# A change to a kernel

A Trainium2 kernel in raw Bass. Each change is traced through the code before it is run; then its result is given, and at the end why.

## The inputs

From the reference program:

~~~python
kernel_name = 'mk_sandwich_d1_jaxref_r4_37f604'
~~~

The reference program's inputs, by name, type and shape:

~~~text
L0_attn_x: float32 [4, 2048, 256]
L0_ffn_wqkv: float32 [2, 256, 1536]
L0_ffn_q_scale: float32 [2, 64]
L0_ffn_k_scale: float32 [2, 64]
L0_ffn_wo: float32 [2, 512, 256]
L0_ffn_ln_g: float32 [2, 256]
L0_ffn_ln_b: float32 [2, 256]
L0_ffn_w1: float32 [2, 256, 1364]
L0_ffn_b1: float32 [2, 1364]
L0_ffn_w2: float32 [2, 682, 256]
L0_ffn_b2: float32 [2, 256]
~~~

## The kernel

This version passes the check below. Parts that the changes do not touch are left out, as marked.

~~~python
from contextlib import ExitStack
import numpy as np
import concourse.bass as bass
import concourse.mybir as mybir
F32, F32R = mybir.dt.float32, mybir.dt.float32r
F16, BF16, I32 = mybir.dt.float16, mybir.dt.bfloat16, mybir.dt.int32
ALU = mybir.AluOpType
ACT = mybir.ActivationFunctionType
AX = mybir.AxisListType
RED_MAX = bass.bass_isa.ReduceOp.max
ds = bass.ds
P = 128
B, S, D = 4, 2048, 256
KD = D // P
WPB = S // P
NW = B * WPB
LAYERS, HEADS, DH = 2, 8, 64
INNER = HEADS * DH
HP = HEADS // 2
HID = int(D * 4 * 2 / 3)
HC = -(-HID // P)
HPAD = HC * P
EPS = 1e-5
QK_SCALE = 8.0
MASKED, ABOVE_ALL = 1e30, 3e38
EVEN_MASK, ODD_MASK = 3, 4
XS_SCALE = 2.0 ** 9
W1_TOP = 2.0 ** 13
NT = LAYERS * NW
BLOCKS_PER_BATCH = WPB + 1
STREAM_BLOCKS = NT + NT // WPB
SLOTS = 4
LAST_SLOT = NT + 5
FILL_GROUPS = 2
PARTS = ((0, 0), (0, 1), (1, 0))
HALVINGS = DH.bit_length() - 1
W1_BANKS = (0, 1, 6, 3, 4, 5)
def wait(eng, sem, count):
    if not (isinstance(count, int) and count <= 0):
        eng.wait_ge(sem, count)
def wait_apart(eng, sem, count, passed):
    if not (isinstance(count, int) and count <= 0):
        eng.wait_ge(sem, count)
        eng.sem_inc(passed, 1)
def stream_block(t):
    return t + t // WPB + 1
def phase_a(nc, x_in, ident_in, x2_dram, xs_dram, xp_dram):
# ... lines 48 to 58 left out
    with ExitStack() as ctx:
        def sb(name, shape, dt=F32):
            return ctx.enter_context(nc.sbuf_tensor("a_" + name, shape, dt))
        def sem(name):
            return ctx.enter_context(nc.semaphore("a_" + name))
# ... lines 64 to 68 left out
        E = sb("E", [P, 2, WPB, S], F16)
# ... lines 70 to 89 left out
        ps = ctx.enter_context(nc.psum_tensor("a_ps", [P, 8, 512], F32))
# ... lines 91 to 158 left out
            def norm(g):
                pool.wait_ge(varn_ready, g + 1)
                nc.gpsimd.tensor_tensor(rstd_n[:], var_n[:], mhalf[:, 0:1], ALU.pow).then_inc(rstdn_ready, 1)
            def low_part(n, u):
                pool.wait_ge(xn_hi, n + 1)
                nc.gpsimd.tensor_tensor(xn_hl[:, u, 1, :], xn[:, ds(n % WPB, 1), :], xn_hl[:, u, 0, :], ALU.subtract).then_inc(xn_lo, 1)
# ... lines 165 to 181 left out
                def norms(i, u, more):
                    g = b * WPB + i
                    pool.wait_ge(varc_ready, g + 1)
                    nc.gpsimd.tensor_tensor(pow_c[:], var_c[:], mhalf[:, 0:1], ALU.pow).then_inc(powc, 1)
                    pool.wait_ge(powc, g + 1)
                    nc.gpsimd.tensor_tensor(rstd_c[:], pow_c[:], unscale[:], ALU.mult).then_inc(rstdc_ready, 1)
                    if more:
                        norm(g + 1)
                    pool.wait_ge(varx_ready, g + 1)
                    nc.gpsimd.tensor_tensor(rstd_x[:], var_x[:], mhalf[:, 0:1], ALU.pow).then_inc(rstdx_ready, 1)
                    if more:
                        low_part(g + 1 + WPB, 1 - u)
# ... lines 194 to 201 left out
        def _(dve):
            dve.wait_ge(consts_in, 16)
            nc.vector.tensor_copy(ident[:], ident_f[:]).then_inc(consts, 1)
            def prep_stats(g):
                tile = xn[:, ds(g % WPB, 1), :]
                nc.vector.bn_stats(st_n[:], tile).then_inc(stn, 1)
                wait_apart(dve, stn, g + 1, passed_dve)
                nc.vector.bn_aggr(mv_n[:], st_n[:]).then_inc(mvn, 1)
                dve.wait_ge(mvn, g + 1)
                nc.vector.tensor_scalar(var_n[:], mv_n[:, 1:2], EPS, None, ALU.add).then_inc(varn_ready, 1)
            def normalise(n, u, mean, rstd):
                tile = xn[:, ds(n % WPB, 1), :]
                nc.vector.tensor_scalar(tile, tile, mean, rstd, ALU.subtract, ALU.mult).then_inc(xn_ready, 1)
                dve.wait_ge(xn_ready, n + 1)
                wait(dve, trans_done, n - 1)
                nc.vector.tensor_scalar(xn_hl[:, u, 0, :], tile, 1.0, None, ALU.mult).then_inc(xn_hi, 1)
# ... lines 218 to 228 left out
            with dve.Fori(0, B) as b:
                def row_max(j):
                    g = b * WPB + j
                    u = j % 2
                    for part in range(2):
                        dve.wait_ge(scores_done, 2 * g + part + 1)
                        banks = ds(chunks * u + part * (chunks - 1), 1 if part else chunks - 1)
                        nc.vector.tensor_reduce(negmax_part[:, ds(u, 1), part], ps[:, banks, :].rearrange("p c n -> p (c n)"),
                                                AX.X, ALU.max, negate=True).then_inc(part_max, 1)
                    dve.wait_ge(part_max, 2 * g + 2)
                    nc.vector.tensor_tensor(negmax[:, ds(u, 1)], negmax_part[:, ds(u, 1), 0], negmax_part[:, ds(u, 1), 1], ALU.min).then_inc(max_ready, 1)
                def low_part(j):
                    g = b * WPB + j
                    u = j % 2
                    dve.wait_ge(e_full, e_full_start + 2 * g + 2)
                    nc.vector.tensor_scalar(colsum_s[:, ds(u, 1)], colsum[:, ds(u, 1), 0], colsum[:, ds(u, 1), 1], 1.0 / XS_SCALE,
                                            ALU.add, ALU.mult).then_inc(sum_scaled, 1)
                    nc.vector.tensor_tensor(E[:, 1, ds(j, 1), :], e32[:], E[:, 0, ds(j, 1), :], ALU.subtract).then_inc(e_lo, 1)
                    dve.wait_ge(sum_scaled, g + 1)
                    dve.wait_ge(xs_full, xs_full_start + g - 1)
                    nc.vector.reciprocal(inv_sum[:, ds(u, 1)], colsum_s[:, ds(u, 1)]).then_inc(inv_ready, 1)
# ... lines 250 to 254 left out
                def next_stats(i):
                    g = b * WPB + i
                    if isinstance(i, int) and i % (WPB // loads) == 0:
                        wait_apart(dve, x_loaded, x_loaded_start + 16 * (b * loads + i // (WPB // loads) + 1), passed_dve)
                    prep_stats(g)
                def next_norm(i, u):
                    g = b * WPB + i
                    dve.wait_ge(rstdn_ready, g + 1)
                    normalise(g + WPB, u, mv_n[:, 0:1], rstd_n[:])
                def finish(i, bank, more):
# ... lines 265 to 290 left out
                    dve.wait_ge(xo_out[u], 16 * (g // 2) + 16)
                    nc.vector.tensor_scalar(xo[:, u, :], x2[:, u, :], mv_x[:, 0:1], rstd_x[:], ALU.subtract, ALU.mult).then_inc(xo_ready, 1)
                next_stats(0)
                next_norm(0, 0)
# ... lines 295 to 302 left out
        def _(act):
            def keep_transposed(n, u):
                act.wait_ge(trans_done, n + 1)
                nc.scalar.copy(xnT[:, :, :, ds((n % WPB) * P, P)], ps_tr[u]).then_inc(xnT_ready, 1)
            with act.Fori(0, WPB // 2) as h:
                for u in range(2):
                    keep_transposed(2 * h + u, u)
            with act.Fori(0, B) as b:
                with act.Fori(0, WPB // 2) as h:
                    for u in range(2):
# ... lines 313 to 315 left out
                        act.wait_ge(max_ready, g + 1)
                        nc.scalar.activation(E[:, 0, ds(j, 1), :], scores, ACT.Exp, bias=negmax[:, u:u + 1]).then_inc(e_hi, 1)
                        act.wait_ge(e_lo, e_lo_start + g)
                        for half in range(2):
# ... lines 320 to 326 left out
        def _(pe):
            def transposes(n, u):
                pe.wait_ge(xn_lo, n + 1)
                wait(pe, xnT_ready, n - 1)
                for part in range(2):
                    for k in range(KD):
                        last = nc.tensor.transpose(ps_tr[u][:, part, k, :], xn_hl[:, u, part, k * P:(k + 1) * P], ident[:])
                last.then_inc(trans_done, 1)
            pe.wait_ge(consts, 1)
            for n in range(2):
# ... lines 337 to 340 left out
            with pe.Fori(0, B) as b:
                with pe.Fori(0, WPB // 2) as h:
                    for u in range(2):
                        g = b * WPB + 2 * h + u
                        rows = ds((2 * h + u) * P, P)
                        for n in range(chunks):
# ... lines 347 to 353 left out
                            if n >= chunks - 2:
                                last.then_inc(scores_done, 1)
                def products(i, bank, j):
                    for a, c in ((0, 0), (0, 1), (1, 0)):
                        last = nc.tensor.matmul(ps[:, bank, 0:D], E[:, a, j, ds(i * P, P)], xs[:, c, j, :],
                                                start=(j == 0 and a == 0 and c == 0), stop=(j == WPB - 1 and a == 1))
                    if j == WPB - 1:
                        last.then_inc(ctx_done, 1)
                def context(i, bank):
                    pe.wait_ge(ctx_free, b * WPB + i + 1)
                    for j in range(WPB):
                        products(i, bank, j)
# ... lines 366 to 385 left out
def in_range(t):
    return not isinstance(t, int) or 0 <= t < NT
def slots(eng, run):
    per_layer = NW // SLOTS
    done = 0
    for l in range(LAYERS):
        first = l * per_layer + FILL_GROUPS
        end = min((l + 1) * per_layer, NT // SLOTS - 1)
        for s in range(done, first * SLOTS):
            run(s, s % SLOTS, s // 2, lambda t: t // NW)
        with eng.Fori(first, end) as i:
            for r in range(SLOTS):
                run(SLOTS * i + r, r, SLOTS // 2 * i + r // 2, lambda t: l)
        done = end * SLOTS
    for s in range(done, LAST_SLOT + 1):
        run(s, s % SLOTS, s // 2, lambda t: t // NW)
def phase_b(nc, w, consts, x2_dram, xs_dram, xp_dram, rot_dram, out):
# ... lines 403 to 409 left out
    HALF = D // 2
    with ExitStack() as keep:
        def sb(name, shape, dt=F32):
            return keep.enter_context(nc.sbuf_tensor("b_" + name, shape, dt))
# ... lines 414 to 424 left out
        ps = keep.enter_context(nc.psum_tensor("b_ps", [P, 8, 512], F32))
        with ExitStack() as ctx:
            def sb(name, shape, dt=F32):
                return ctx.enter_context(nc.sbuf_tensor("p_" + name, shape, dt))
            def sem(name):
                return ctx.enter_context(nc.semaphore("p_" + name))
# ... lines 431 to 449 left out
            def _(sp):
                sp.dma_start(wqkv_f[:].rearrange("p l k n -> p (l k) n"), w["wqkv"].rearrange("l (k p) n -> p (l k) n", p=P)).then_inc(loaded_qkv, 16)
                sp.wait_ge(cleared, 3)
                for l in range(LAYERS):
                    for half in range(2):
                        sp.dma_start(w1_f[:, l, :, half * HPAD:half * HPAD + HID],
                                     w["w1"][l, :, half * HID:(half + 1) * HID].rearrange("(k p) n -> p k n", p=P)).then_inc(loaded_w1, 16)
                        b1_half = w["b1"][l, half * HID:(half + 1) * HID]
                        sp.dma_start(b1_f[:, l, half, 0:full], b1_half[0:full * P].rearrange("(c p) -> p c", p=P), allow_slow_non_contiguous=True).then_inc(loaded_w1, 16)
                        sp.dma_start(b1_f[0:rest, l, half, full:HC], b1_half[full * P:HID].rearrange("(p c) -> p c", c=1), allow_slow_non_contiguous=True).then_inc(loaded_w1, 16)
                    sp.dma_start(w2[:, l, 0:full, :], w["w2"][l, 0:full * P, :].rearrange("(c p) d -> p c d", p=P)).then_inc(loaded_w1, 16)
                sp.dma_start(b2[:], w["b2"].partition_broadcast(P)).then_inc(loaded_wo, 16)
                sp.dma_start(lg[:], w["ln_g"].rearrange("l (k p) -> p l k", p=P), allow_slow_non_contiguous=True).then_inc(loaded, 16)
                sp.dma_start(lb[:], w["ln_b"].rearrange("l (k p) -> p l k", p=P), allow_slow_non_contiguous=True).then_inc(loaded, 16)
                sp.dma_start(w2[0:rest, :, full, :], w["w2"][:, full * P:HID, :].rearrange("l p d -> p l d")).then_inc(loaded, 16)
                sp.dma_start(ident_f[:], consts["ident"]).then_inc(loaded, 16)
# ... lines 466 to 469 left out
                for n, name in enumerate(("q_scale", "k_scale")):
                    half = DH // 2
                    sp.dma_start(head_scale[:, n, 0], w[name].partition_broadcast(P)).then_inc(loaded_rot, 16)
                    sp.dma_start(head_scale[:, n, 1, :, 0:half], w[name][:, half:DH].partition_broadcast(P)).then_inc(loaded_rot, 16)
                    sp.dma_start(head_scale[:, n, 1, :, half:DH], w[name][:, 0:half].partition_broadcast(P)).then_inc(loaded_rot, 16)
                sp.dma_start(wo_f[:].rearrange("p l h d -> p (l h) d"), w["wo"].rearrange("l (h p) d -> p (l h) d", p=P)).then_inc(loaded_wo, 16)
                sp.wait_ge(loaded_wo, 32)
# ... lines 477 to 481 left out
            def _(pool):
                nc.gpsimd.memset(w1_f[:, :, :, HID:HPAD], 0.0).then_inc(cleared, 1)
                nc.gpsimd.memset(w1_f[:, :, :, HPAD + HID:2 * HPAD], 0.0)
                nc.gpsimd.memset(b1_f[:, :, :, full:HC], 0.0).then_inc(cleared, 1)
                nc.gpsimd.memset(w2[:, :, full, :], 0.0).then_inc(cleared, 1)
                nc.gpsimd.memset(mhalf[:], -0.5).then_inc(cleared, 1)
                pool.wait_ge(cleared, 4)
                pool.wait_ge(top_ready, LAYERS)
                nc.gpsimd.partition_all_reduce(top_all[:], top[:], P, RED_MAX).then_inc(top_shared, 1)
                pool.wait_ge(top_shared, 1)
            @block.tensor
            def _(pe):
                pe.wait_ge(loaded_w1, 16 * DMAS_W1)
                pe.wait_ge(loaded, 16 * DMAS)
                pe.wait_ge(cleared, 4)
                for l in range(LAYERS):
                    for c in range(2 * HC):
                        for k in range(KD):
                            last = nc.tensor.matmul(ps[:, l, c:c + 1], w1_f[:, l, k, c * P:(c + 1) * P], lb[:, l, k:k + 1], start=(k == 0), stop=(k == KD - 1))
                last.then_inc(bias_done, 1)
            @block.scalar
            def _(act):
                act.wait_ge(loaded_qkv, 16)
                for l in range(LAYERS):
                    nc.scalar.copy(wqkv[:, l, 0], wqkv_f[:, l]).then_inc(qkv_hi, 1)
                act.wait_ge(loaded_wo, 32)
                for l in range(LAYERS):
                    nc.scalar.copy(wo[:, l, 0], wo_f[:, l]).then_inc(wo_hi, 1)
            @block.vector
            def _(dve):
# ... lines 512 to 519 left out
                for l in range(LAYERS):
                    nc.vector.tensor_reduce(top[:, l:l + 1], w1_f[:, l].rearrange("p k n -> p (k n)"), AX.X, ALU.max, apply_absolute_value=True).then_inc(top_ready, 1)
                for l in range(LAYERS):
                    dve.wait_ge(qkv_hi, l + 1)
# ... lines 524 to 527 left out
                for n in range(4):
                    for l in range(LAYERS):
                        windows = rot_all[:, n, l * WPB:(l + 1) * WPB, :]
                        nc.vector.tensor_tensor(windows, windows, head_scale[:, n // 2, n % 2, l:l + 1, :].to_broadcast([P, WPB, DH]), ALU.mult).then_inc(rot_scaled, 1)
                dve.wait_ge(top_shared, 1)
                nc.vector.tensor_scalar(top_min[:], top_all[:], 1e-30, None, ALU.max).then_inc(step, 1)
# ... lines 534 to 547 left out
                    nc.vector.tensor_scalar(w2[:, l], w2[:, l], w1_unit[:, l:l + 1], None, ALU.mult)
                    nc.vector.tensor_tensor(b1g[:, l, :], ps[:, l, HC:2 * HC], b1_f[:, l, 1, :], ALU.add)
                    nc.vector.tensor_tensor(b1_f[:, l, 0, :], ps[:, l, 0:HC], b1_f[:, l, 0, :], ALU.add).then_inc(bias_added, 1)
                    dve.wait_ge(bias_added, l + 1)
                    nc.vector.tensor_scalar(b1a[:, l, :], b1_f[:, l, 0, :], w1_scale[:, l:l + 1], None, ALU.mult)
        with ExitStack() as ctx:
            def sb(name, shape, dt=F32):
                return ctx.enter_context(nc.sbuf_tensor("b_" + name, shape, dt))
            def sem(name):
                return ctx.enter_context(nc.semaphore("b_" + name))
            rot = sb("rot", [P, 2, 4, DH])
            hx = sb("hx", [P, 2, D])
            xr = sb("xr", [P, 2, D])
            hT_hi, hT_lo = sb("hT_hi", [P, KD, P], F32R), sb("hT_lo", [P, KD, P], F32R)
            v = sb("v", [P, 4, INNER])
            kT = sb("kT", [P, 2, HEADS, 2 * P], F32R)
            sq = sb("sq", [P, 2 * HEADS, DH])
            ss_min = sb("ss_min", [P, 2 * HEADS])
            rn = sb("rn", [P, 2, 2 * HEADS])
            t1, t2 = sb("t1", [P, 2, INNER]), sb("t2", [P, 2, INNER])
            qr, kr = sb("qr", [P, INNER]), sb("kr", [P, INNER])
            qT = sb("qT", [P, 2, HP, P], F32R)
            negmax = sb("negmax", [P, HEADS])
            mask_now = sb("mask_now", [P, 2 * P], BF16)
            probs = sb("probs", [P, HEADS, 2 * P])
            rowsum, rinv = sb("rowsum", [P, HEADS]), sb("rinv", [P, HEADS])
            probsT = sb("probsT", [P, HP, 512])
            oT = sb("oT", [P, 2, HP, P], F32R)
            xp = sb("xp", [P, 2, D])
            xb = sb("xb", [P, 4, D])
            h2 = sb("h2", [P, 2, D])
            st2, mv2, var2, rstd2 = sb("st2", [P, 6]), sb("mv2", [P, 2]), sb("var2", [P, 1]), sb("rstd2", [P, 1])
            xh, xh_hl = sb("xh", [P, D]), sb("xh_hl", [P, 2, D], F16)
            h2T = sb("h2T", [P, 2, KD, 2 * P], F16)
            gl = sb("gl", [P, 2, 2 * P])
            hid = sb("hid", [P, HC, 2 * P])
            xpp = sb("xpp", [P, 2, D])
            stf, mvf = sb("stf", [P, 2, 6]), sb("mvf", [P, 2, 2])
            varf, rstdf = sb("varf", [P, 2]), sb("rstdf", [P, 2])
            x2 = sb("x2", [P, 2, D])
            fin = sb("fin", [P, 2, D])
            rot_loaded, passed_dve, passed_sp = sem("rot_loaded"), sem("passed_dve"), sem("passed_sp")
            hx_loaded, xr_loaded, h2_loaded, x2_loaded = (sem(n) for n in ("hx_loaded", "xr_loaded", "h2_loaded", "x2_loaded"))
            xp_stored, xpp_stored, fin_stored = (sem(n) for n in ("xp_stored", "xpp_stored", "fin_stored"))
            hT_done, hT_hi_kept, hT_lo_kept = (sem(n) for n in ("hT_done", "hT_hi_kept", "hT_lo_kept"))
            v_done, q_done, k_done, v_kept = (sem(n) for n in ("v_done", "q_done", "k_done", "v_kept"))
            q_sq, k_sq = sem("q_sq"), sem("k_sq")
            q_terms, k_terms = sem("q_terms"), sem("k_terms")
            ss_halved, ss_ready, rn_ready = sem("ss_halved"), sem("ss_ready"), sem("rn_ready")
            qr_ready, kr_sum, kr_ready = sem("qr_ready"), sem("kr_sum"), sem("kr_ready")
            kT_done, qT_done, kT_hi, kT_lo, qT_hi, qT_lo = (sem(n) for n in (
                "kT_done", "qT_done", "kT_hi", "kT_lo", "qT_hi", "qT_lo"))
            scores_done, mask_ready = sem("scores_done"), sem("mask_ready")
            scores_kept, exp_done = sem("scores_kept"), sem("exp_done")
            rinv_ready, probs_ready = sem("rinv_ready"), sem("probs_ready")
            pT_done, pT_kept = sem("pT_done"), sem("pT_kept")
            pv_done, oT_hi, oT_lo, wo_done, xp_ready, xb_ready = (sem(n) for n in ("pv_done", "oT_hi", "oT_lo", "wo_done", "xp_ready", "xb_ready"))
            st2_ready, mv2_ready, var2_ready, rstd2_ready = (sem(n) for n in ("st2_ready", "mv2_ready", "var2_ready", "rstd2_ready"))
            xh_ready, xh_hi, xh_lo, h2T_done, h2T_kept = (sem(n) for n in ("xh_ready", "xh_hi", "xh_lo", "h2T_done", "h2T_kept"))
            w1_done, gelu_done, hid_ready = sem("w1_done"), sem("gelu_done"), sem("hid_ready")
            w2_done, xpp_ready = sem("w2_done"), sem("xpp_ready")
            stf_ready, mvf_ready, varf_ready = sem("stf_ready"), sem("mvf_ready"), sem("varf_ready")
            rstdf_ready, xf_ready, fin_ready = sem("rstdf_ready"), sem("xf_ready"), sem("fin_ready")
            ps_h2T = ps[:, 7, 0:D].bitcast(F16).rearrange("p (a k n) -> p a k n", a=2, k=KD)
            vk_cleared = sem("vk_cleared")
            block = ctx.enter_context(nc.Block())
            def by_head(ap):
                return ap.rearrange("p (h d) -> p h d", d=DH)
            def by_pair(ap):
                return ap.rearrange("p (h n) -> p h n", h=HP)
            @block.sync
            def _(sp):
                def load_hx(t, parity):
                    n = stream_block(t)
                    sp.dma_start(hx[:, parity, 0:HALF], xs_v[:, ds(n, 1), 0:HALF]).then_inc(hx_loaded, 16)
                    sp.dma_start(hx[:, parity, HALF:D], xs_prev[:, ds(n - 1, 1), HALF:D]).then_inc(hx_loaded, 16)
                def load_rot(t, parity):
                    sp.dma_start(rot[:, parity], rot_v[:, ds((t // NW) * WPB + t % WPB, 1), :]).then_inc(rot_loaded, 16)
                load_hx(0, 0)
                load_rot(0, 0)
                def run(s, r, pairs, layer):
                    j = pairs - 3
                    f = j - NW // 2
                    if r % 2 == 0 and in_range(2 * j) and layer(2 * j) == 0:
# ... lines 632 to 667 left out
            def _(pe):
                def transpose_hx(t, r):
                    pe.wait_ge(hx_loaded, 32 * (t + 1))
                    wait(pe, h2T_kept, t - 3)
                    for k in range(KD):
                        last = nc.tensor.transpose(ps[:, 7, k * P:(k + 1) * P], hx[:, r % 2, k * P:(k + 1) * P], ident_f[:])
                    last.then_inc(hT_done, 1)
                def transpose_h2(t):
                    if in_range(t):
                        pe.wait_ge(xh_hi, t + 1)
                        pe.wait_ge(xh_lo, t + 1)
                        if in_range(t + 1):
                            pe.wait_ge(oT_lo, t + 2)
                        else:
                            pe.wait_ge(h2T_kept, t)
                        for part in range(2):
                            for k in range(KD):
                                last = nc.tensor.transpose(ps_h2T[:, part, k, :], xh_hl[:, part, k * P:(k + 1) * P], ident_h[:])
                        last.then_inc(h2T_done, 1)
                def run(s, r, pairs, layer):
                    t = s - 1
                    if in_range(t):
                        pe.wait_ge(kr_ready, t + 1)
                        wait(pe, scores_kept, HEADS * t)
                        if r % 2 == 1:
                            wait(pe, hid_ready, HC * (pairs - 2) + W1_BANKS.index(6) + 1)
                        for p in range(HP):
                            last = nc.tensor.transpose(ps[:, 6, p * P:(p + 1) * P], kr[:, p * P:(p + 1) * P], ident_f[:])
                        last.then_inc(kT_done, 1)
                        pe.wait_ge(qr_ready, t + 1)
                        pe.wait_ge(v_kept, t + 1)
                        wait(pe, xp_ready, s - 2)
                        for p in range(HP):
                            last = nc.tensor.transpose(ps[:, 2, p * P:(p + 1) * P], qr[:, p * P:(p + 1) * P], ident_f[:])
                        last.then_inc(qT_done, 1)
                    if in_range(s):
                        pe.wait_ge(hT_hi_kept, s + 1)
                        pe.wait_ge(hT_lo_kept, s + 1)
                        for bank, done in ((0, q_done), (1, k_done), (2, v_done)):
                            if bank == 2:
                                wait(pe, qT_lo, s)
                            else:
                                wait(pe, (q_terms, k_terms)[bank], 3 * s)
                                if r % 2 == 1:
                                    wait(pe, hid_ready, HC * (pairs - 2) + bank + 1)
                            for k in range(KD):
                                for a, hT, part in ((0, hT_hi, 0), (1, hT_hi, 1), (2, hT_lo, 0)):
                                    last = nc.tensor.matmul(ps[:, bank, :], hT[:, k, :],
                                                            wqkv[:, ds(layer(s), 1), part, k, bank * INNER:(bank + 1) * INNER],
                                                            start=(k == 0 and a == 0), stop=(k == KD - 1 and a == 2))
                            last.then_inc(done, 1)
                    t = s - 2
                    if in_range(t):
                        if r % 2 == 0:
                            wait(pe, xpp_ready, s - 4)
                        else:
                            wait(pe, hid_ready, HC * (pairs - 1))
                        for p in range(HP):
                            if p == HP - 1 and in_range(s - 1):
                                pe.wait_ge(kT_lo, 2 * s)
                            pe.wait_ge(probs_ready, HEADS * t + 2 * p + 2)
                            for n in range(4):
                                last = nc.tensor.transpose(ps[:, 3 + p, n * P:(n + 1) * P],
                                                           probs[:, 2 * p + n // 2, (n % 2) * P:(n % 2 + 1) * P], ident_f[:])
                            last.then_inc(pT_done, 1)
                        pe.wait_ge(v_kept, t + 1)
                        if not in_range(s):
                            pe.wait_ge(h2T_kept, s - 3)
                        for p in range(HP):
                            pe.wait_ge(pT_kept, HP * t + p + 1)
                            for c in range(2):
                                window = (r - 2 - (r + c) % 2) % 4
                                for h in range(2):
                                    last = nc.tensor.matmul(ps[h * DH:(h + 1) * DH, 7, p * P:(p + 1) * P],
                                                            v[:, window, (2 * p + h) * DH:(2 * p + h + 1) * DH],
                                                            probsT[:, p, (2 * h + c) * P:(2 * h + c + 1) * P],
                                                            start=(c == 0), stop=(c == 1))
                        last.then_inc(pv_done, 1)
                    t = s - 1
                    if in_range(t):
                        pe.wait_ge(kT_lo, 2 * (t + 1))
                        pe.wait_ge(qT_lo, t + 1)
                        for p in range(HP):
                            if p == HP // 2:
                                transpose_h2(s - 3)
                            for h in range(2):
                                for a, (qp, kp) in enumerate(PARTS):
                                    last = nc.tensor.matmul(ps[:, 3 + p, h * 2 * P:(h + 1) * 2 * P], qT[:, qp, p, :], kT[:, kp, 2 * p + h, :],
                                                            start=(a == 0), stop=(a == 2))
                            last.then_inc(scores_done, 1)
                    else:
                        transpose_h2(s - 3)
                    t = s - 2
                    if in_range(t):
                        pe.wait_ge(oT_lo, t + 1)
                        if in_range(s):
                            pe.wait_ge(v_kept, s + 1)
                        else:
                            pe.wait_ge(xp_ready, s - 2)
                        for p in range(HP):
                            for a, (op, wp) in enumerate(PARTS):
                                last = nc.tensor.matmul(ps[:, 2, 0:D], oT[:, op, p, :], wo[:, ds(layer(t), 1), wp, p, :],
                                                        start=(p == 0 and a == 0), stop=(p == HP - 1 and a == 2))
                        last.then_inc(wo_done, 1)
                    if in_range(s + 1):
                        transpose_hx(s + 1, r + 1)
                    j = pairs - 2
                    if r % 2 == 0 and in_range(2 * j):
# ... lines 776 to 778 left out
                        for c, bank in enumerate(W1_BANKS):
                            if bank < 2 and in_range(s):
                                pe.wait_ge((q_terms, k_terms)[bank], 3 * (s + 1))
                            if bank > 2 and in_range(s - 1):
                                pe.wait_ge(scores_kept, HEADS * (s - 1) + 2 * (bank - 3) + 2)
                            for half in range(2):
                                for k in range(KD):
                                    for a, (wp, hp) in enumerate(PARTS):
                                        first = half * HPAD + c * P
                                        last = nc.tensor.matmul(ps[:, bank, half * 2 * P:(half + 1) * 2 * P],
                                                                w1[:, ds(layer(2 * j), 1), wp, k, first:first + P], h2T[:, hp, k, :],
                                                                start=(k == 0 and a == 0), stop=(k == KD - 1 and a == 2))
                            last.then_inc(w1_done, 1)
                    if r % 2 == 1 and in_range(2 * j):
                        pe.wait_ge(hid_ready, HC * (j + 1))
                        if in_range(s - 1):
                            pe.wait_ge(scores_kept, HEADS * (s - 1) + 2)
                        for n in range(2):
                            for c in range(HC):
                                last = nc.tensor.matmul(ps[:, 3, n * D:(n + 1) * D], hid[:, c, n * P:(n + 1) * P], w2[:, ds(layer(2 * j), 1), c, :],
                                                        start=(c == 0), stop=(c == HC - 1))
                        last.then_inc(w2_done, 1)
                transpose_hx(0, 0)
                slots(pe, run)
            @block.scalar
            def _(act):
                def keep_hT(t):
                    act.wait_ge(hT_done, t + 1)
                    wait(act, k_done, t)
                    nc.scalar.copy(hT_hi[:], ps[:, 7, 0:D].rearrange("p (k n) -> p k n", k=KD)).then_inc(hT_hi_kept, 1)
                def keep_h2T(t, r, pairs):
                    if in_range(t):
                        act.wait_ge(h2T_done, t + 1)
                        if r % 2 == 1:
                            wait(act, w1_done, HC * (pairs - 1))
                        n = (r - 3) % 2
                        nc.scalar.copy(h2T[:, :, :, n * P:(n + 1) * P], ps_h2T).then_inc(h2T_kept, 1)
                def run(s, r, pairs, layer):
                    t = s - 1
                    if in_range(t):
                        act.wait_ge(kT_done, t + 1)
                        wait(act, scores_done, HP * t)
                        par = (r - 1) % 2
                        for h in range(2):
                            rows = slice(h * DH, (h + 1) * DH)
                            nc.scalar.copy(kT[rows, 0, h::2, par * P:(par + 1) * P], by_pair(ps[rows, 6, :])).then_inc(kT_hi, 1)
                        act.wait_ge(qT_done, t + 1)
                        nc.scalar.copy(qT[:, 0], by_pair(ps[:, 2, :])).then_inc(qT_hi, 1)
                    if in_range(s):
                        wait(act, ss_ready, s)
                        act.wait_ge(q_done, s + 1)
                        nc.scalar.activation(sq[:, 0:HEADS, :], by_head(ps[:, 0, :]), ACT.Square).then_inc(q_sq, 1)
                        act.wait_ge(k_done, s + 1)
                        nc.scalar.activation(sq[:, HEADS:2 * HEADS, :], by_head(ps[:, 1, :]), ACT.Square).then_inc(k_sq, 1)
                        act.wait_ge(v_done, s + 1)
                        wait(act, pv_done, s - 2)
                        nc.scalar.copy(v[:, r, :], ps[:, 2, :]).then_inc(v_kept, 1)
                    t = s - 2
                    if in_range(t):
                        wait(act, pv_done, t)
                        for p in range(HP):
                            act.wait_ge(pT_done, HP * t + p + 1)
                            nc.scalar.copy(probsT[:, p, :], ps[:, 3 + p, :]).then_inc(pT_kept, 1)
                        act.wait_ge(pv_done, t + 1)
                        wait(act, wo_done, t)
                        nc.scalar.copy(oT[:, 0], by_pair(ps[:, 7, :])).then_inc(oT_hi, 1)
                    t = s - 1
                    if in_range(t):
                        for p in range(HP):
                            if p == HP // 2:
                                keep_h2T(s - 3, r, pairs)
                            for h in range(2 * p, 2 * p + 2):
                                act.wait_ge(scores_kept, HEADS * t + h + 1)
                                nc.scalar.activation(probs[:, h, :], probs[:, h, :], ACT.Exp, bias=negmax[:, h:h + 1], scale=-1.0,
                                                     accum_out=rowsum[:, h:h + 1]).then_inc(exp_done, 1)
                    else:
                        keep_h2T(s - 3, r, pairs)
                    if in_range(s + 1):
                        keep_hT(s + 1)
                    j = pairs - 2
                    if r % 2 == 0 and in_range(2 * j):
                        for c, bank in enumerate(W1_BANKS):
                            wait(act, hid_ready, HC * j + c - 1)
                            act.wait_ge(w1_done, HC * j + c + 1)
                            nc.scalar.activation(gl[:, c % 2, :], ps[:, bank, 2 * P:4 * P], ACT.Gelu,
                                                 bias=b1g[:, ds(layer(2 * j), 1), c], scale=w1_unit[:, ds(layer(2 * j), 1)]).then_inc(gelu_done, 1)
                act.wait_ge(vk_cleared, 2)
                keep_hT(0)
                slots(act, run)
            @block.vector
            def _(dve):
                def keep_hT(t):
                    dve.wait_ge(hT_hi_kept, t + 1)
                    nc.vector.tensor_tensor(hT_lo[:], ps[:, 7, 0:D].rearrange("p (k n) -> p k n", k=KD), hT_hi[:], ALU.subtract).then_inc(hT_lo_kept, 1)
                def rotate(s, r, n, squared, terms, used):
                    if in_range(s):
                        dve.wait_ge(rot_loaded, 16 * (s + 1))
                        dve.wait_ge(squared, s + 1)
                        wait(dve, used, s)
                        x = by_head(ps[:, n, :])
                        half = DH // 2
                        def factor(which, lo, hi):
                            return rot[:, r % 2, which:which + 1, lo:hi].to_broadcast([P, HEADS, hi - lo])
                        t2_h = by_head(t2[:, n, :])
                        nc.vector.tensor_tensor(by_head(t1[:, n, :]), x, factor(2 * n, 0, DH), ALU.mult).then_inc(terms, 1)
                        nc.vector.tensor_tensor(t2_h[:, :, 0:half], x[:, :, half:DH], factor(2 * n + 1, 0, half), ALU.mult).then_inc(terms, 1)
                        nc.vector.tensor_tensor(t2_h[:, :, half:DH], x[:, :, 0:half], factor(2 * n + 1, half, DH), ALU.mult).then_inc(terms, 1)
                def floor_norms(s):
                    if in_range(s):
                        dve.wait_ge(ss_halved, HALVINGS * (s + 1))
                        wait(dve, rn_ready, s)
                        nc.vector.tensor_scalar(ss_min[:], sq[:, :, 0], 1e-24, None, ALU.max).then_inc(ss_ready, 1)
                def layer_output(j, r, layer):
                    if r % 2 == 0 and in_range(2 * j):
                        dve.wait_ge(w2_done, j + 1)
                        if layer(2 * j) == 0:
                            wait(dve, xpp_stored, 16 * j)
                        else:
                            dve.wait_ge(xpp_stored, 16 * (NW // 2))
                        for n in range(2):
                            dve.wait_ge(xb_ready, 2 * j + n + 1)
                            nc.vector.tensor_tensor(xpp[:, n, :], ps[:, 3, n * D:(n + 1) * D], xb[:, (r - 6 + n) % 4, :], ALU.add).then_inc(xpp_ready, 1)
                def output_stats(j, r, layer):
                    f = j - NW // 2
                    if r % 2 == 0 and in_range(2 * j) and layer(2 * j) == 1:
                        for n in range(2):
                            dve.wait_ge(xpp_ready, 2 * j + n + 1)
                            nc.vector.bn_stats(stf[:, n, :], xpp[:, n, :]).then_inc(stf_ready, 1)
                        for n in range(2):
                            wait_apart(dve, stf_ready, 2 * f + n + 1, passed_dve)
                            nc.vector.bn_aggr(mvf[:, n, :], stf[:, n, :]).then_inc(mvf_ready, 1)
                        dve.wait_ge(mvf_ready, 2 * f + 2)
                        nc.vector.tensor_scalar(varf[:], mvf[:, :, 1], EPS, None, ALU.add).then_inc(varf_ready, 1)
                def output_norm(j, r, layer):
                    f = j - NW // 2
                    if r % 2 == 0 and in_range(2 * j) and layer(2 * j) == 1:
                        dve.wait_ge(rstdf_ready, f + 1)
                        wait(dve, fin_stored, 16 * f)
                        for n in range(2):
                            nc.vector.tensor_scalar(fin[:, n, :], xpp[:, n, :], mvf[:, n, 0:1], rstdf[:, n:n + 1],
                                                    ALU.subtract, ALU.mult).then_inc(xf_ready, 1)
                def oT_low(t):
                    if in_range(t):
                        dve.wait_ge(oT_hi, t + 1)
                        nc.vector.tensor_tensor(oT[:, 1], by_pair(ps[:, 7, :]), oT[:, 0], ALU.subtract).then_inc(oT_lo, 1)
                def run(s, r, pairs, layer):
                    t = s - 1
                    if in_range(t):
                        par = (r - 1) % 2
                        for h in range(2):
                            rows = slice(h * DH, (h + 1) * DH)
                            at = (rows, slice(h, HEADS, 2), slice(par * P, (par + 1) * P))
                            dve.wait_ge(kT_hi, 2 * t + h + 1)
                            nc.vector.tensor_tensor(kT[at[0], 1, at[1], at[2]], by_pair(ps[rows, 6, :]), kT[at[0], 0, at[1], at[2]],
                                                    ALU.subtract).then_inc(kT_lo, 1)
                        dve.wait_ge(qT_hi, t + 1)
                        nc.vector.tensor_tensor(qT[:, 1], by_pair(ps[:, 2, :]), qT[:, 0], ALU.subtract).then_inc(qT_lo, 1)
                    layer_output(pairs - 3, r, layer)
                    t = s - 3
                    if in_range(t):
                        dve.wait_ge(h2_loaded, 32 * (t + 1))
                        nc.vector.bn_stats(st2[:], h2[:, (r - 3) % 2, :]).then_inc(st2_ready, 1)
                        wait_apart(dve, st2_ready, t + 1, passed_dve)
                        nc.vector.bn_aggr(mv2[:], st2[:]).then_inc(mv2_ready, 1)
                        dve.wait_ge(mv2_ready, t + 1)
                        nc.vector.tensor_scalar(var2[:], mv2[:, 1:2], EPS, None, ALU.add).then_inc(var2_ready, 1)
                    rotate(s, r, 0, q_sq, q_terms, qr_ready)
                    t = s - 3
                    if in_range(t):
                        dve.wait_ge(rstd2_ready, t + 1)
                        wait(dve, xh_lo, t)
                        nc.vector.tensor_scalar(xh[:], h2[:, (r - 3) % 2, :], mv2[:, 0:1], rstd2[:], ALU.subtract, ALU.mult).then_inc(xh_ready, 1)
                        dve.wait_ge(xh_ready, t + 1)
                        wait(dve, h2T_done, t)
# ... lines 953 to 956 left out
                    if in_range(t):
                        dve.wait_ge(rn_ready, t + 1)
                        which = mask_now[:] if r == 1 else mask[:, EVEN_MASK if r == 3 else ODD_MASK, :]
                        if r == 1:
                            dve.wait_ge(mask_ready, t // SLOTS + 1)
                        wait(dve, pT_done, HP * t)
                        for p in range(HP):
                            if p == HP - 1:
                                floor_norms(s)
                            wait_apart(dve, scores_done, HP * t + p + 1, passed_dve)
                            for h in range(2 * p, 2 * p + 2):
                                nc.vector.tensor_tensor_reduce(probs[:, h, :], ps[:, 3 + p, (h % 2) * 2 * P:(h % 2 + 1) * 2 * P], which,
# ... lines 969 to 972 left out
                    def normalise(p):
                        t = s - 1
                        if in_range(t):
                            dve.wait_ge(exp_done, HEADS * t + 2 * p + 2)
                            nc.vector.reciprocal(rinv[:, 2 * p:2 * p + 2], rowsum[:, 2 * p:2 * p + 2]).then_inc(rinv_ready, 1)
                            dve.wait_ge(rinv_ready, HP * t + p + 1)
                            for h in range(2 * p, 2 * p + 2):
                                nc.vector.tensor_scalar(probs[:, h, :], probs[:, h, :], rinv[:, h:h + 1], None, ALU.mult).then_inc(probs_ready, 1)
# ... lines 981 to 1005 left out
            def _(pool):
                def run(s, r, pairs, layer):
                    if r == 0 and in_range(s):
                        wait(pool, scores_kept, HEADS * (s - 3))
                        nc.gpsimd.tensor_copy(mask_now[:], mask[:, ds((s // SLOTS) % (WPB // SLOTS), 1), :]).then_inc(mask_ready, 1)
                    t = s - 3
                    if in_range(t):
                        pool.wait_ge(var2_ready, t + 1)
                        nc.gpsimd.tensor_tensor(rstd2[:], var2[:], mhalf[:, 0:1], ALU.pow).then_inc(rstd2_ready, 1)
                        pool.wait_ge(xh_hi, t + 1)
                        nc.gpsimd.tensor_tensor(xh_hl[:, 1, :], xh[:], xh_hl[:, 0, :], ALU.subtract).then_inc(xh_lo, 1)
                    if in_range(s):
                        pool.wait_ge(q_terms, 3 * (s + 1))
# ... lines 1019 to 1028 left out
                        pool.wait_ge(ss_ready, s + 1)
                        wait(pool, scores_kept, HEADS * (s - 1))
                        nc.gpsimd.tensor_tensor(rn[:, r % 2, :], ss_min[:], mhalf[:], ALU.pow).then_inc(rn_ready, 1)
                    j = pairs - 3
# ... lines 1033 to 1036 left out
                    if in_range(s):
# ... lines 1038 to 1040 left out
                        nc.gpsimd.tensor_tensor(by_head(kr[:]), by_head(t1[:, 1, :]),
                                                rn[:, r % 2, HEADS:2 * HEADS].unsqueeze(2).to_broadcast([P, HEADS, DH]), ALU.mult).then_inc(kr_ready, 1)
                    t = s - 2
                    if in_range(t):
                        pool.wait_ge(xp_ready, t + 1)
                        wait(pool, xpp_ready, t - 3)
                        nc.gpsimd.tensor_tensor(xb[:, (r - 2) % 4, :], xp[:, r % 2, :], b2[:, ds(layer(t), 1), :], ALU.add).then_inc(xb_ready, 1)
                    j = pairs - 3
                    f = j - NW // 2
                    if r % 2 == 0 and in_range(2 * j) and layer(2 * j) == 1:
                        pool.wait_ge(xf_ready, 2 * f + 2)
                        pool.wait_ge(x2_loaded, 16 * (f + 1))
                        nc.gpsimd.tensor_tensor(fin[:], fin[:], x2[:], ALU.add).then_inc(fin_ready, 1)
                nc.gpsimd.memset(v[:], 0.0).then_inc(vk_cleared, 1)
                nc.gpsimd.memset(kT[:].bitcast(F32), 0.0).then_inc(vk_cleared, 1)
                slots(pool, run)
def build(nc, x, wqkv, q_scale, k_scale, wo, ln_g, ln_b, w1, b1, w2, b2, ident, rot, mask, out):
    x2_dram = nc.dram_tensor("x2_dram", [NW * P, D], F32).ap()
    xs_dram = nc.dram_tensor("xs_dram", [STREAM_BLOCKS * P, D], F32).ap()
    xp_dram = nc.dram_tensor("xp_dram", [STREAM_BLOCKS * P, D], F32).ap()
    rot_dram = nc.dram_tensor("rot_dram", [LAYERS * S, 4, DH], F32).ap()
    phase_a(nc, x, ident, x2_dram, xs_dram, xp_dram)
    weights = dict(wqkv=wqkv, q_scale=q_scale, k_scale=k_scale, wo=wo, ln_g=ln_g, ln_b=ln_b, w1=w1, b1=b1, w2=w2, b2=b2)
    phase_b(nc, weights, dict(ident=ident, rot=rot, mask=mask), x2_dram, xs_dram, xp_dram, rot_dram, out)
def rotary_tables():
    f = np.float32
    half = np.arange(0, DH, 2, dtype=f)
    inv_freq = f(1) / np.power(10000.0, (half / f(DH)).astype(np.float64)).astype(f)
    t = np.arange(S, dtype=f)
    freqs = t[:, None] * inv_freq[None, :]
    base = (half + f(0.4 * DH)) / f(1.4 * DH)
# ... lines 1072 to 1074 left out
    both = lambda lo, hi: np.concatenate([lo, hi], axis=1)
# ... lines 1076 to 1078 left out
def window_masks():
    i, j = np.arange(P)[:, None], np.arange(P)[None, :]
    own, before = np.where(j <= i, 0.0, MASKED), np.where(j >= i, 0.0, MASKED)
    none = np.full((P, P), MASKED)
    kinds = [(own, none)] + (WPB // SLOTS - 1) * [(own, before)] + [(before, own)]
    return np.stack([np.concatenate(kind, axis=1) for kind in kinds]).astype(np.float32)
_INS = ["L0_attn_x", "L0_ffn_wqkv", "L0_ffn_q_scale", "L0_ffn_k_scale", "L0_ffn_wo", "L0_ffn_ln_g", "L0_ffn_ln_b", "L0_ffn_w1", "L0_ffn_b1",
        "L0_ffn_w2", "L0_ffn_b2"]
def kernel(**inputs):
# ... lines 1088 to 1094 left out
    args = [nc.dram_tensor(name, a.shape, mybir.dt.from_np(a.dtype), kind="ExternalInput").ap() for name, a in arrays.items()]
    out = nc.dram_tensor("out_0_dram", (B, S, D), F32, kind="ExternalOutput").ap()
# ... lines 1097 to 1100 left out
~~~

## The check

Each version is built for the chip and then run in the instruction-level simulator with its race detector on. The run must end, and the outputs must be finite and agree with the reference within bounds. A version can fail by a data race, a semaphore race, a deadlock, NaN or inf, wrong values, a read of memory that it has not written, or a refusal by the build. The simulator fills memory that was never written with NaN and refuses most reads of bytes that still belong to an earlier tile.

## Change 1, to the kernel above

~~~diff
--- before.py
+++ after.py
@@ -560,13 +560,14 @@
             xr = sb("xr", [P, 2, D])
             hT_hi, hT_lo = sb("hT_hi", [P, KD, P], F32R), sb("hT_lo", [P, KD, P], F32R)
             v = sb("v", [P, 4, INNER])
-            kT = sb("kT", [P, 2, HEADS, 2 * P], F32R)
+            kT = sb("kT", [P, HEADS, 2 * P], F32R)
+            kT_low = sb("kT_low", [P, HEADS, 2 * P], F32R)
             sq = sb("sq", [P, 2 * HEADS, DH])
             ss_min = sb("ss_min", [P, 2 * HEADS])
             rn = sb("rn", [P, 2, 2 * HEADS])
             t1, t2 = sb("t1", [P, 2, INNER]), sb("t2", [P, 2, INNER])
             qr, kr = sb("qr", [P, INNER]), sb("kr", [P, INNER])
-            qT = sb("qT", [P, 2, HP, P], F32R)
+            qT = sb("qT", [P, HEADS, P], F32R)
             negmax = sb("negmax", [P, HEADS])
             mask_now = sb("mask_now", [P, 2 * P], BF16)
             probs = sb("probs", [P, HEADS, 2 * P])
@@ -597,6 +598,7 @@
             qr_ready, kr_sum, kr_ready = sem("qr_ready"), sem("kr_sum"), sem("kr_ready")
             kT_done, qT_done, kT_hi, kT_lo, qT_hi, qT_lo = (sem(n) for n in (
                 "kT_done", "qT_done", "kT_hi", "kT_lo", "qT_hi", "qT_lo"))
+            kT_both = sem("kT_both")
             scores_done, mask_ready = sem("scores_done"), sem("mask_ready")
             scores_kept, exp_done = sem("scores_kept"), sem("exp_done")
             rinv_ready, probs_ready = sem("rinv_ready"), sem("probs_ready")
@@ -613,6 +615,7 @@
             block = ctx.enter_context(nc.Block())
             def by_head(ap):
                 return ap.rearrange("p (h d) -> p h d", d=DH)
+            half_rows = [slice(h * DH, (h + 1) * DH) for h in range(2)]
             def by_pair(ap):
                 return ap.rearrange("p (h n) -> p h n", h=HP)
             @block.sync
@@ -705,7 +708,7 @@
                         pe.wait_ge(hT_lo_kept, s + 1)
                         for bank, done in ((0, q_done), (1, k_done), (2, v_done)):
                             if bank == 2:
-                                wait(pe, qT_lo, s)
+                                wait(pe, qT_lo, 2 * s)
                             else:
                                 wait(pe, (q_terms, k_terms)[bank], 3 * s)
                                 if r % 2 == 1:
@@ -746,14 +749,15 @@
                     t = s - 1
                     if in_range(t):
                         pe.wait_ge(kT_lo, 2 * (t + 1))
-                        pe.wait_ge(qT_lo, t + 1)
+                        pe.wait_ge(kT_both, 2 * (t + 1))
+                        pe.wait_ge(qT_lo, 2 * (t + 1))
                         for p in range(HP):
                             if p == HP // 2:
                                 transpose_h2(s - 3)
                             for h in range(2):
-                                for a, (qp, kp) in enumerate(PARTS):
-                                    last = nc.tensor.matmul(ps[:, 3 + p, h * 2 * P:(h + 1) * 2 * P], qT[:, qp, p, :], kT[:, kp, 2 * p + h, :],
-                                                            start=(a == 0), stop=(a == 2))
+                                scores = ps[:, 3 + p, h * 2 * P:(h + 1) * 2 * P]
+                                nc.tensor.matmul(scores, qT[:, 2 * p + h, :], kT[:, 2 * p + h, :], start=True, stop=False)
+                                last = nc.tensor.matmul(scores, qT[:, 2 * p + h, :], kT_low[:, 2 * p + h, :], start=False, stop=True)
                             last.then_inc(scores_done, 1)
                     else:
                         transpose_h2(s - 3)
@@ -819,11 +823,14 @@
                         act.wait_ge(kT_done, t + 1)
                         wait(act, scores_done, HP * t)
                         par = (r - 1) % 2
-                        for h in range(2):
-                            rows = slice(h * DH, (h + 1) * DH)
-                            nc.scalar.copy(kT[rows, 0, h::2, par * P:(par + 1) * P], by_pair(ps[rows, 6, :])).then_inc(kT_hi, 1)
+                        for h, rows in enumerate(half_rows):
+                            nc.scalar.copy(kT[rows, h::2, par * P:(par + 1) * P], by_pair(ps[rows, 6, :])).then_inc(kT_hi, 1)
                         act.wait_ge(qT_done, t + 1)
-                        nc.scalar.copy(qT[:, 0], by_pair(ps[:, 2, :])).then_inc(qT_hi, 1)
+                        for h, rows in enumerate(half_rows):
+                            nc.scalar.copy(qT[rows, h::2, :], by_pair(ps[rows, 2, :])).then_inc(qT_hi, 1)
+                        for h, rows in enumerate(half_rows):
+                            act.wait_ge(kT_hi, 2 * t + h + 1)
+                            nc.scalar.copy(kT[half_rows[1 - h], h::2, par * P:(par + 1) * P], kT[rows, h::2, par * P:(par + 1) * P]).then_inc(kT_both, 1)
                     if in_range(s):
                         wait(act, ss_ready, s)
                         act.wait_ge(q_done, s + 1)
@@ -862,7 +869,7 @@
                             act.wait_ge(w1_done, HC * j + c + 1)
                             nc.scalar.activation(gl[:, c % 2, :], ps[:, bank, 2 * P:4 * P], ACT.Gelu,
                                                  bias=b1g[:, ds(layer(2 * j), 1), c], scale=w1_unit[:, ds(layer(2 * j), 1)]).then_inc(gelu_done, 1)
-                act.wait_ge(vk_cleared, 2)
+                act.wait_ge(vk_cleared, 3)
                 keep_hT(0)
                 slots(act, run)
             @block.vector
@@ -925,14 +932,13 @@
                     t = s - 1
                     if in_range(t):
                         par = (r - 1) % 2
-                        for h in range(2):
-                            rows = slice(h * DH, (h + 1) * DH)
-                            at = (rows, slice(h, HEADS, 2), slice(par * P, (par + 1) * P))
+                        for h, rows in enumerate(half_rows):
                             dve.wait_ge(kT_hi, 2 * t + h + 1)
-                            nc.vector.tensor_tensor(kT[at[0], 1, at[1], at[2]], by_pair(ps[rows, 6, :]), kT[at[0], 0, at[1], at[2]],
+                            nc.vector.tensor_tensor(kT_low[rows, h::2, par * P:(par + 1) * P], by_pair(ps[rows, 6, :]), kT[rows, h::2, par * P:(par + 1) * P],
                                                     ALU.subtract).then_inc(kT_lo, 1)
-                        dve.wait_ge(qT_hi, t + 1)
-                        nc.vector.tensor_tensor(qT[:, 1], by_pair(ps[:, 2, :]), qT[:, 0], ALU.subtract).then_inc(qT_lo, 1)
+                        for h, rows in enumerate(half_rows):
+                            dve.wait_ge(qT_hi, 2 * t + h + 1)
+                            nc.vector.tensor_tensor(qT[half_rows[1 - h], h::2, :], by_pair(ps[rows, 2, :]), qT[rows, h::2, :], ALU.subtract).then_inc(qT_lo, 1)
                     layer_output(pairs - 3, r, layer)
                     t = s - 3
                     if in_range(t):
@@ -1053,6 +1059,7 @@
                         nc.gpsimd.tensor_tensor(fin[:], fin[:], x2[:], ALU.add).then_inc(fin_ready, 1)
                 nc.gpsimd.memset(v[:], 0.0).then_inc(vk_cleared, 1)
                 nc.gpsimd.memset(kT[:].bitcast(F32), 0.0).then_inc(vk_cleared, 1)
+                nc.gpsimd.memset(kT_low[:].bitcast(F32), 0.0).then_inc(vk_cleared, 1)
                 slots(pool, run)
 def build(nc, x, wqkv, q_scale, k_scale, wo, ln_g, ln_b, w1, b1, w2, b2, ident, rot, mask, out):
     x2_dram = nc.dram_tensor("x2_dram", [NW * P, D], F32).ap()
~~~

### Trace

1. The diff, hunk by hunk.
- Allocation: `kT` becomes [P, 8, 256], `kT_low` [P, 8, 256] is new, `qT` goes from [P, 2, 4, 128] to [P, 8, 128].
- New semaphore `kT_both`; new helper `half_rows` = partitions 0:64 and 64:128.
- PE: the bank 2 wait becomes `qT_lo >= 2*s`; scores wait on `kT_both` and `qT_lo` at `2*(t+1)`; three matmuls per head become two.
- ACT: two `kT` copies from bank 6, two `qT` copies from bank 2 (`qT_hi` now +2 per window), two `kT` to `kT` copies into the other partition half; `vk_cleared >= 3`.
- DVE: `kT_low` written from bank 6; the q low part goes to the other half of `qT`, in two pieces.
- Pool: memset of `kT_low`.

2. Space. `kT` was 2·8·256·4 = 16384 B per partition; `kT` plus `kT_low` are 8192 + 8192. `qT` stays 4096 B. SBUF use is unchanged, with one more semaphore.

3. Arithmetic. After the transpose of `kr[:, p*P:(p+1)*P]`, bank 6 rows 0:64 hold head 2p and rows 64:128 hold head 2p+1. For head index 2p+h, with own half `rows` and the other half:
- `qT`: own = q_hi, other = q_lo.
- `kT`: own = k_hi, other = k_hi (copied).
- `kT_low`: own = k_lo, other = 0 from the memset, never rewritten.
The first matmul contracts 128 partitions to q_hi·k_hi + q_lo·k_hi, the second adds q_hi·k_lo + q_lo·0. These are the three terms of `PARTS`. At t = 0 the columns of parity 1 are memset zeros in both tensors. Every `qT` element is written before the matmul: heads 0::2 get rows 0:64 from ACT and rows 64:128 from DVE, heads 1::2 the reverse. Values agree.

4. PSUM flags. h = 0 finishes its start/stop pair in bank 3+p before h = 1 issues `start=True`. The Trainium skill, PSUM — Partial Sum Buffer, says that such a start clears the written bits of the bank and not its data, and nothing accumulates on columns 0:256 afterwards. Both halves hold their sums.

5. Operand legality. The ACT copy has one SBUF input at partition 0 and its output at 64, or the reverse, 64 partitions each, both F32R. The DVE subtraction has one PSUM input and one SBUF input, both starting at `rows`, with the output shifted by 64. The Trainium skill, VectorE: DVE Perf Modes, has the back end compare start partitions of SBUF inputs only; there is one here, and the page's model treats an output in another quadrant than the last output as a held instruction. The printed lines show no refusal. On an F32R input to an ACT copy the Trainium skill does not say.

6. Semaphore counts. `kT_hi`, `kT_lo`, `kT_both`, `qT_hi`, `qT_lo` each reach 2(t+1) after window t: 2 at t = 0, 66 at t = 32, 256 at t = NT−1 = 127. PE's `wait(pe, qT_lo, 2 * s)` needs both q low parts of t = s−1, whose inputs `qT_done` PE issued earlier in slot s. `pe.wait_ge(kT_lo, 2 * s)` is unchanged and still matches. ACT's self wait `kT_hi >= 2*t + h + 1` follows its own increments. Each semaphore has one incrementing engine; `vk_cleared` has three Pool increments, and ACT waits for all three. No cycle appears among these.

7. SBUF ordering of `kT`, `kT_low`, `qT`. Is a write of window t ordered after the scores of t−1? ACT passes `wait(act, scores_done, HP * t)` before all six copies; DVE's writes follow `kT_hi` or `qT_hi` increments issued after that wait. The first `kT_low` write follows `kT_hi >= 1`, which follows `vk_cleared >= 3`, so the memset is covered. The `kT_both` copy h = 0 reads rows 0:64, even heads, after `kT_hi >= 2t+1` and writes rows 64:128, even heads. DVE h = 1 reads rows 64:128, odd heads: different bytes. In `qT`, DVE h = 0 writes rows 64:128 even heads while ACT h = 1 writes rows 64:128 odd heads: different bytes again. PE reads only after all three semaphores reach 2(t+1). SBUF is in order.

8. Bank 6. ACT reads `ps[0:64, 6]`, then `ps[64:128, 6]`; DVE reads rows 0:64 after `kT_hi >= 2t+1` and rows 64:128 after `2t+2`. The only overlap is DVE on quadrants 0–1 with ACT on quadrants 2–3. The PSUM page states that different quadrants of one bank may be accessed together, while the same bank and quadrant collides even for two reads. The `kT_both` copies touch no PSUM. Closed by the waits on `kT_hi`.

9. Bank 2, the newly split reads. At s = 1, t = 0: PE writes bank 2 after `v_kept >= 1` and raises `qT_done` = 1. ACT reads rows 0:64 (`qT_hi` = 1), then rows 64:128 (`qT_hi` = 2). DVE reads rows 0:64 at `qT_hi >= 1`, rows 64:128 at `>= 2`: the same quadrant pattern as step 8, so no collision. Who writes bank 2 next? The v matmuls, behind `qT_lo >= 2*s` = 2, which follows both DVE reads, and these follow both ACT reads. At s = 128, where `in_range(s)` is false, t = 127: the next writer is the `wo` matmul for t = 126, issued after PE passed `qT_lo >= 256` in the scores block. Covered at both ends and in the middle (s = 33: 66).

10. Neighbours on ACT and DVE. The `kT_both` copies sit before `wait(act, ss_ready, s)` and delay the Square activations only. Copy h = 1 reads rows 64:128 odd heads, not what copy h = 0 wrote. On DVE, the q subtraction h = 1 reads rows 64:128 odd heads, and h = 0 wrote even heads there. No same-engine read after write is added. For the quadrant hang, no new DVE instruction has two SBUF inputs. No block with waits was removed.

11. Other users of the changed counts. `qT_hi` and `qT_lo` doubled; the printed users are those in steps 6 and 9. Parts of `run` are left out (PE 776–778, SP 632–667, DVE 953–956 and 981–1005, Pool 1019–1040) and are not guessed at. Pool's rewrite of `qr` and `kr` is unchanged by the diff, and the transposes reading them keep their place in PE's stream.

12. Weighing. No fault was found on the printed lines. The riskiest new access is the cross-half write into `qT` by DVE beside ACT's second read of bank 2 and its second write of `qT`; `dve.wait_ge(qT_hi, 2 * t + h + 1)` with the even/odd head split closes it, and `wait(pe, qT_lo, 2 * s)` protects the bank. The remaining risks are a refusal of the partition-shifted F32R copy and a small change of rounding from summing the terms in two matmuls. The forecast is that the version passes.

Verdict before the run: it passes the check (chance of passing: 80 in 100).

### Result

The version passed the check.

## Why change 1 passed

A near version failed with a data race:

~~~text
PsumBankConflict: PSUM bank conflict (core 0): PE WRITE(b_ps) and the earlier PE WRITE(b_ps) both use PSUM bank 3, partitions 0-31, and nothing orders them: the earlier instruction is PE instruction #5026 and engine PE is only synchronized with PE instructions through #5006. PSUM collision: two Tensor Engine matmuls from different row tiles (stationary operands at SBUF partitions 0 and 64, tiling mode 64x128) write the same PSUM bank quadrant (partitions 0-127 and 0-127) without ordering. The PE array runs different row tiles of one tiling mode concurrently; on trn2 this is NRT error 1004 (PSUM_COLLISION) at 4 or more fp32 columns per matmul and silently wrong sums at 1-2 columns.
[cut]
~~~

From that version to this one:

~~~diff
--- before.py
+++ after.py
@@ -562,5 +562,5 @@
             v = sb("v", [P, 4, INNER])
             kT = sb("kT", [P, HEADS, 2 * P], F32R)
-            kT_low = sb("kT_low", [P, HP, 2 * P], F32R)
+            kT_low = sb("kT_low", [P, HEADS, 2 * P], F32R)
             sq = sb("sq", [P, 2 * HEADS, DH])
             ss_min = sb("ss_min", [P, 2 * HEADS])
@@ -755,8 +755,8 @@
                             if p == HP // 2:
                                 transpose_h2(s - 3)
-                            for h, rows in enumerate(half_rows):
+                            for h in range(2):
                                 scores = ps[:, 3 + p, h * 2 * P:(h + 1) * 2 * P]
                                 nc.tensor.matmul(scores, qT[:, 2 * p + h, :], kT[:, 2 * p + h, :], start=True, stop=False)
-                                last = nc.tensor.matmul(scores, qT[rows, 2 * p + h, :], kT_low[rows, p, :], start=False, stop=True)
+                                last = nc.tensor.matmul(scores, qT[:, 2 * p + h, :], kT_low[:, 2 * p + h, :], start=False, stop=True)
                             last.then_inc(scores_done, 1)
                     else:
@@ -935,5 +935,5 @@
                         for h, rows in enumerate(half_rows):
                             dve.wait_ge(kT_hi, 2 * t + h + 1)
-                            nc.vector.tensor_tensor(kT_low[rows, :, par * P:(par + 1) * P], by_pair(ps[rows, 6, :]), kT[rows, h::2, par * P:(par + 1) * P],
+                            nc.vector.tensor_tensor(kT_low[rows, h::2, par * P:(par + 1) * P], by_pair(ps[rows, 6, :]), kT[rows, h::2, par * P:(par + 1) * P],
                                                     ALU.subtract).then_inc(kT_lo, 1)
                         for h, rows in enumerate(half_rows):
~~~

The weakest place is bank `3 + p`. Both heads of a pair write it, on all 128 partitions, with no wait between their matmuls.

The deciding rule is in the message and in the Trainium skill, PSUM — Partial Sum Buffer, which agree: TensorE writes from different row tiles of one tiling mode into one bank and quadrant collide unless synchronised.

The near version's second matmul read `qT[rows, 2 * p + h, :]` against `kT_low[rows, p, :]`. That is a 64-row tile starting at partition 0 for h = 0 and at 64 for h = 1, which matches "stationary operands at SBUF partitions 0 and 64, tiling mode 64x128". Bank 3 is p = 0, so the pair is likely those two matmuls. Whether the 128-row matmul between them separates them on a chip is not run.

This version writes the same bank, still without a wait. It is protected by `nc.tensor.matmul(scores, qT[:, 2 * p + h, :], kT_low[:, 2 * p + h, :], start=False, stop=True)`, which contracts all 128 partitions, so no second row tile exists. That form needs one `kT_low` slot per head, `[P, HEADS, 2 * P]`. DVE fills only `kT_low[rows, h::2, ...]` and the memset leaves the other half zero, so the q low part stored in that half of `qT` adds nothing. This version on a chip: not run.

The trace in hindsight. The trace never tested the row-tile rule. Step 3 came nearest, noting the 128-partition contraction and the zero half of `kT_low`. Step 4 checked bank 3+p for flags only, and step 12 named `qT` as the riskiest access.

Step 10 is false twice. "No same-engine read after write is added": the two `kT_both` copies read `kT[rows, ...]` that ACT just wrote, guarded by `act.wait_ge(kT_hi, 2 * t + h + 1)`. "Delay the Square activations only": the `v` copy and later ACT work also queue behind them.

The counts 16384, 4096, 66 and 256 hold. Step 11 spoke for the printed lines only; its list of left-out lines omits DVE 969–972 and counts some printed Pool lines as left out. The pass settles step 5's doubt on the shifted F32R copy and the rounding doubt, for the build and simulator only.

To carry over. When a change alters which partitions a matmul's operands span, list every matmul writing the same PSUM bank and check whether two of them are partial-row tiles starting at different partitions with no wait between them. A full 128-partition contraction over a zeroed half avoids that pair, provided the zeros, and finite values in the other operand's half that faces them, are written before the first read.
